# A change to a kernel

A Trainium2 kernel in Tile. Each change is traced through the code before it is run; then its result is given, and at the end why.

## The inputs

From the reference program:

~~~python
kernel_name = 'mk_decoder_preln_d1_seqx_r8_5eba38'
~~~

The reference program's inputs, by name, type and shape:

~~~text
x: float32 [2, 256, 512]
ctx_4096: float32 [2, 512, 512]
L0_attn_norm_w: float32 [512]
L0_attn_in_proj_w: float32 [18560, 512]
L0_attn_conv_w: float32 [10240, 4]
L0_attn_conv_b: float32 [10240]
L0_attn_dt_bias: float32 [128]
L0_attn_A_log: float32 [128]
L0_attn_Dp: float32 [128]
L0_attn_gnorm_w: float32 [8192]
L0_attn_out_proj_w: float32 [512, 8192]
L0_xattn_x1_scale: float32 [1]
L0_xattn_x1_zp: float32 [1]
L0_xattn_x2_scale: float32 [1]
L0_xattn_x2_zp: float32 [1]
L0_ffn_W: float32 [512, 512]
L0_ffn_b: float32 [512]
L0_ffn_A: float32 [512, 32]
L0_ffn_Bmat: float32 [32, 512]
L0_ffn_LiMEs: float32 [8, 32]
~~~

## The kernel

This version passes the check below.

~~~python
from contextlib import ExitStack
import concourse.bass as bass
import concourse.tile as tile
from concourse import bass_isa, mybir
from concourse._compat import with_exitstack
F32 = mybir.dt.float32
AF = mybir.ActivationFunctionType
ALU = mybir.AluOpType
AX = mybir.AxisListType
PSUM = bass.MemoryType.PSUM
P = 128
NB = 2
NT = 4
T = NT * P
S = T // NB
D = 512
KD = D // P
NG = 8
GJ = 8
HD = 64
DI = NG * GJ * P
NE = 8
RANK = 32
NA = T // 2
NR = T + NB * P
WARMUP = 20
ROUND = 12582912.0
GATE0, HID0, B0, C0, DT0 = 0, 64, 128, 136, 144
def power(nc, pool, var, n, name):
    r0 = pool.tile([P, n], F32, tag="rs_r0", name=f"r0_{name}")
    ex = pool.tile([P, n], F32, tag="rs_ex", name=f"ex_{name}")
    nc.gpsimd.memset(ex[:], -0.5)
    nc.gpsimd.tensor_tensor(r0[:], var, ex[:], ALU.pow)
    return r0
def newton(engine, pool, out, r0, var, n, name):
    t0 = pool.tile([P, n], F32, tag="rs_t0", name=f"t0_{name}")
    engine.tensor_tensor(t0[:], r0[:], r0[:], ALU.mult)
    engine.tensor_tensor(t0[:], t0[:], var, ALU.mult)
    engine.tensor_scalar(t0[:], t0[:], -0.5, 1.5, ALU.mult, ALU.add)
    engine.tensor_tensor(out, r0[:], t0[:], ALU.mult)
@with_exitstack
def kernel_body(
    ctx: ExitStack,
    tc: tile.TileContext,
    x: bass.AP,
    ctx_kv: bass.AP,
    norm_w: bass.AP,
    in_w: bass.AP,
    conv_w: bass.AP,
    conv_b: bass.AP,
    dt_bias: bass.AP,
    a_log: bass.AP,
    d_skip: bass.AP,
    gnorm_w: bass.AP,
    out_w: bass.AP,
    x1_scale: bass.AP,
    x1_zp: bass.AP,
    x2_scale: bass.AP,
    x2_zp: bass.AP,
    ffn_w: bass.AP,
    ffn_b: bass.AP,
    ffn_a: bass.AP,
    ffn_bm: bass.AP,
    limes: bass.AP,
    limes_t: bass.AP,
    out: bass.AP,
):
    nc = tc.nc
    manual = {mybir.EngineType.PE, mybir.EngineType.Pool, mybir.EngineType.DVE, mybir.EngineType.Activation}
    ctx.enter_context(tc.manual_schedule(engines=manual))
    const = ctx.enter_context(tc.tile_pool(name="const", bufs=1))
    wpool = ctx.enter_context(tc.tile_pool(name="weights", bufs=4))
    small = ctx.enter_context(tc.tile_pool(name="small", bufs=2))
    acc = const.tile([P, NT, D], F32, name="acc")
    nc.scalar.preload_act_table_set("natural_log_exp_and_others")
    for t in range(NT):
        nc.sync.dma_start(out=acc[:, t, :], in_=x[t * P : (t + 1) * P, :])
    ones = const.tile([P, P], F32, name="ones")
    ramp = const.tile([P, P], F32, name="ramp")
    ident = const.tile([P, P], F32, name="ident")
    nw = const.tile([P, KD], F32, name="nw")
    nc.sync.dma_start(out=nw[:], in_=norm_w)
    dtb = const.tile([P, 1], F32, name="dtb")
    alog = const.tile([P, 1], F32, name="alog")
    cw = const.tile([P, 80, 4], F32, name="cw")
    cb = const.tile([P, 80], F32, name="cb")
    ncw = const.tile([P, NG, 4], F32, name="ncw")
    gw = const.tile([P, NG * GJ], F32, name="gw")
    dsk = const.tile([P, NG * GJ], F32, name="dsk")
    sc = const.tile([P, 4], F32, name="sc")
    rsc = const.tile([P, 4], F32, name="rsc")
    hT = const.tile([P, KD, T], F32, name="hT")
    dt = const.tile([P, NT, P], F32, name="dt")
    dram = ctx.enter_context(tc.tile_pool(name="scratch", bufs=1, space=bass.MemoryType.DRAM))
    decays = dram.tile([P, NR], F32, name="decays")
    kvq = dram.tile([NB * 2, P, 2, D], F32, name="kvq")
    main = ctx.enter_context(ExitStack())
    ps_y = main.enter_context(tc.tile_pool(name="ps_y", bufs=1, space=PSUM))
    ps_misc = main.enter_context(tc.tile_pool(name="ps_misc", bufs=1, space=PSUM))
    ps_seed = main.enter_context(tc.tile_pool(name="ps_seed", bufs=1, space=PSUM))
    ps_out = main.enter_context(tc.tile_pool(name="ps_out", bufs=1, space=PSUM))
    pool = main.enter_context(tc.tile_pool(name="main", bufs=2))
    proj = ctx.enter_context(ExitStack())
    ps_proj = proj.enter_context(tc.tile_pool(name="ps_proj", bufs=2, space=PSUM))
    seed = ps_seed.tile([P, T], F32, tag="seed", name="seed")
    nc.vector.memset(ones[:], 1.0)
    nc.vector.tensor_tensor_scan(ramp[:], ones[:], ones[:], 0.0, ALU.mult, ALU.add)
    rowno = ps_misc.tile([P, P], F32, tag="misc", name="rowno")
    nc.tensor.matmul(rowno[:], ramp[0:1, :], ones[0:1, :], start=True, stop=True)
    nc.vector.tensor_tensor(ident[:], rowno[:], ramp[:], ALU.is_equal)
    warmup = ps_out.tile([P, P], F32, tag="po", name="warmup")
    for n in range(WARMUP):
        nc.tensor.matmul(warmup[:], ones[:], ones[:], start=True, stop=True)
    with ExitStack() as first:
        pro = first.enter_context(tc.tile_pool(name="pro", bufs=1))
        wdt = pool.tile([P, KD, P], F32, tag="conv", name="wdt")
        nc.sync.dma_start(out=wdt[:], in_=in_w[DT0])
        for to, of in ((dtb, dt_bias.rearrange("(h o) -> h o", o=1)), (alog, a_log.rearrange("(h o) -> h o", o=1))):
            nc.sync.dma_start(out=to[:], in_=of)
        mv = small.tile([P, NT, 2], F32, name="mv", bufs=1)
        for t in range(NT):
            st = pro.tile([P, 6], F32, tag="st", name=f"st_{t}", bufs=2)
            nc.vector.bn_stats(st[:], acc[:, t, :])
            nc.vector.bn_aggr(mv[:, t, :], st[:])
        both = pro.tile([P, NT], F32, name="both")
        nc.vector.tensor_scalar(both[:], mv[:, :, 1], 1.0 + 1e-5, 1e-10, ALU.mult, ALU.add)
        rboth = pro.tile([P, NT], F32, name="rboth")
        r0 = pro.tile([P, NT], F32, name="r0_both")
        nc.scalar.activation(r0[:], both[:], AF.Ln)
        nc.scalar.activation(r0[:], r0[:], AF.Exp, scale=-0.5)
        newton(nc.vector, small, rboth[:], r0, both[:], NT, "both")
        xh = [wpool.tile([P, 2, D], F32, tag="w", name=f"xh_{n}") for n in range(2)]
        pts = []
        for b in range(NB):
            for t in range(2):
                tt = 2 * b + t
                nc.vector.tensor_scalar(
                    xh[b][:, t, :], acc[:, tt, :], mv[:, tt, 0:1], rboth[:, tt : tt + 1], ALU.subtract, ALU.mult
                )
            if b == 0:
                halves = [
                    ps.tile([P, 2, S], F32, tag=tag, name=f"pt_0_{tag}")[:]
                    for ps, tag in ((ps_misc, "misc"), (ps_y, "py"))
                ]
            else:
                halves = [
                    ps_proj.tile([P, 2, S], F32, tag=tag, name=f"pt_1_{tag}")[:] for tag in "xy"
                ]
            pts.append(halves)
            for k in range(KD):
                for t in range(2):
                    nc.tensor.transpose(
                        halves[k // 2][:, k % 2, t * P : (t + 1) * P], xh[b][:, t, k * P : (k + 1) * P], ident[:]
                    )
        pdt = ps_out.tile([P, T], F32, tag="po", name="pdt")
        for b in range(NB):
            batch = slice(b * S, (b + 1) * S)
            nc.vector.tensor_tensor(
                hT[:, 0:2, batch], pts[b][0], nw[:, 0:2].unsqueeze(2).to_broadcast([P, 2, S]), ALU.mult
            )
            for k in range(2, KD):
                nc.scalar.mul(hT[:, k, batch], pts[b][1][:, k - 2, :], nw[:, k : k + 1])
            for k in range(KD):
                nc.tensor.matmul(pdt[:, batch], wdt[:, k, :], hT[:, k, batch], start=(k == 0), stop=(k == KD - 1))
        nega = pro.tile([P, 1], F32, name="nega")
        nc.scalar.activation(nega[:], alog[:], AF.Exp)
        nc.vector.tensor_scalar(nega[:], nega[:], -1.0, None, ALU.mult)
        soft0, soft1, soft2 = (
            wpool.tile([P, 4 * T], F32, tag="wo", name=f"soft_{n}", bufs=3) for n in range(3)
        )
        e, v, u, lg = (soft0[:, n * T : (n + 1) * T] for n in range(4))
        within, dth, across = soft1[:, 0:T], soft1[:, T : 2 * T], soft2[:, 0 : NB * P]
        nc.scalar.activation(e, pdt[:], AF.Abs, bias=dtb[:])
        nc.scalar.activation(e, e, AF.Exp, scale=-1.0)
        nc.vector.tensor_scalar(v, pdt[:], dtb[:], 0.0, ALU.add, ALU.max)
        nc.vector.tensor_scalar(u, e, 1.0, None, ALU.add)
        nc.scalar.activation(lg, u, AF.Ln)
        nc.vector.scalar_tensor_tensor(u, u, 1.0, e, ALU.subtract, ALU.subtract)
        nc.vector.tensor_tensor(v, v, u, ALU.subtract)
        nc.vector.tensor_tensor(dth, v, lg, ALU.add)
        nc.scalar.activation(within, dth, AF.Exp, scale=nega[:])
        zeros = pro.tile([P, P], F32, name="zeros")
        nc.gpsimd.memset(zeros[:], 0.0)
        for b in range(NB):
            nc.vector.tensor_tensor_scan(
                across[:, b * P : (b + 1) * P],
                within[:, (2 * b + 1) * P : (2 * b + 2) * P],
                zeros[:],
                1.0,
                ALU.mult,
                ALU.add,
            )
        nc.vector.memset(within.rearrange("h (t i) -> h t i", i=P)[:, :, 0:1], 0.0)
        nc.sync.dma_start(out=decays[:, T:NR], in_=across)
        nc.sync.dma_start(out=decays[:, 0:T], in_=within)
    def dt_by_tokens():
        ptd = ps_y.tile([P, NT, P], F32, tag="py", name="ptd")
        for t in range(NT):
            nc.tensor.transpose(ptd[:, t, :], dth[:, t * P : (t + 1) * P], ident[:])
        nc.vector.tensor_copy(dt[:], ptd[:])
    res = {}
    def residual(n):
        if n == 0:
            res["var"] = small.tile([P, NT], F32, name="vare", bufs=1)
            nc.vector.tensor_scalar(res["var"][:], mv[:, :, 1], 1e-5, None, ALU.add)
            res["r0"] = power(nc, small, res["var"][:], NT, "l0")
        elif n == 1:
            res["rstd"] = small.tile([P, NT], F32, name="rstd_l0", bufs=1)
            newton(nc.gpsimd, small, res["rstd"][:], res["r0"], res["var"][:], NT, "l0")
        else:
            t = n - 2
            x1 = pool.tile([P, D], F32, tag="conv", name=f"x1_{t}")
            nc.vector.tensor_scalar(
                x1[:], acc[:, t, :], mv[:, t, 0:1], res["rstd"][:, t : t + 1], ALU.subtract, ALU.mult
            )
            nc.gpsimd.tensor_tensor(acc[:, t, :], acc[:, t, :], x1[:], ALU.add)
    def quantise(n):
        b, m = divmod(n, 2)
        w = wpool.tile([P, 2, D], F32, tag="w", name=f"kvin_{n}")
        nc.sync.dma_start(
            out=w[:], in_=ctx_kv[b, 2 * m * P : (2 * m + 2) * P].rearrange("(k p) n -> p k n", p=P)
        )
        yield
        nc.scalar.activation(w[:], w[:], AF.Relu, bias=sc[:, 3:4], scale=rsc[:, 2:3])
        yield
        nc.vector.tensor_scalar(w[:], w[:], 255.0, ROUND, ALU.min, ALU.add)
        nc.vector.tensor_scalar(w[:], w[:], ROUND, sc[:, 3:4], ALU.subtract, ALU.subtract)
        nc.sync.dma_start(out=kvq[n], in_=w[:])
        yield
    loads = []
    lo, hi = slice(0, KD // 2), slice(KD // 2, KD)
    h00, h10, h11 = hT[:, lo, 0:S], hT[:, hi, 0:S], hT[:, hi, S:T]
    h01 = hT[:, lo, S:T]
    hs = const.tile([P, 4, KD // 2, S], F32, name="hs")
    t1, t2, t3, t4 = (hs[:, n] for n in range(4))
    def sum_inputs():
        nc.gpsimd.tensor_tensor(t1, h00, h01, ALU.subtract)
        nc.gpsimd.tensor_tensor(t2, h11, t1, ALU.add)
        nc.gpsimd.tensor_tensor(t3, h11, h01, ALU.subtract)
        nc.gpsimd.tensor_tensor(t4, t2, h10, ALU.subtract)
    def project(pp, w):
        for k in range(KD):
            nc.tensor.matmul(pp, w[:, k, :], hT[:, k, :], start=(k == 0), stop=(k == KD - 1))
    def multiply(out, w, h, clear=False):
        for k in range(KD // 2):
            nc.tensor.matmul(out, w[:, k, :], h[:, k, :], start=clear and k == 0, stop=(k == KD // 2 - 1), skip_group_check=True)
    def by_batch(ap):
        return ap.rearrange("p (b s) -> p b s", b=NB)
    class Conv:
        def __init__(self, dst, pvs, w, c, name):
            self.dst, self.w = dst, w
            self.a = pool.tile([P, T], F32, tag="conv", name=f"conv_{name}")
            av, n = by_batch(self.a[:]), NB // len(pvs)
            self.parts = [(av[:, i * n : (i + 1) * n], pv) for i, pv in enumerate(pvs)]
            for a, pv in self.parts:
                nc.scalar.activation(a, pv, AF.Identity, bias=cb[:, c : c + 1], scale=w[:, 3:4])
        def finish(self):
            for d in range(1, 4):
                for a, pv in self.parts:
                    nc.vector.scalar_tensor_tensor(
                        a[:, :, d:], pv[:, :, : S - d], self.w[:, 3 - d : 4 - d], a[:, :, d:], ALU.mult, ALU.add
                    )
            nc.scalar.activation(self.dst, self.a[:], AF.Silu)
    class Tile:
        def __init__(self, c):
            self.c, self.name, self.plain = c, f"{c}", c <= GJ
            self.rows = HID0 + c, GATE0 + c
            self.lT, self.mT = [], []
    class State:
        def __init__(self, g):
            self.g, self.name, self.plain = g, f"bc_{g}", g <= 1
            self.rows = B0 + g, C0 + g
    def load(z):
        z.w = wpool.tile([P, 2, KD, P], F32, tag="w", name=f"w_{z.name}")
        for n, r in enumerate(z.rows):
            nc.sync.dma_start(out=z.w[:, n], in_=in_w[r])
        if isinstance(z, Tile):
            z.dec = load_decays(z.c)
    def sum_weights(z):
        if not z.plain:
            a11, a12, a21, a22 = (z.w[:, r, h, :] for r in range(2) for h in (lo, hi))
            s = pool.tile([P, 3, KD // 2, P], F32, tag="ws", name=f"ws_{z.name}")
            s1, s2, s4 = (s[:, n] for n in range(3))
            s3 = a21
            nc.gpsimd.tensor_tensor(s1, a21, a22, ALU.add)
            nc.gpsimd.tensor_tensor(s2, s1, a11, ALU.add)
            nc.gpsimd.tensor_tensor(s3, a21, a11, ALU.add)
            nc.gpsimd.tensor_tensor(s4, s2, a12, ALU.add)
            z.a11, z.a12, z.a22, z.s1, z.s2, z.s3, z.s4 = a11, a12, a22, s1, s2, s3, s4
    def begin(z):
        if isinstance(z, State) and z.plain:
            c = ps_out.tile([P, T], F32, tag="po", name=f"c_{z.g}")
            if z.g == 0:
                b = ps_misc.tile([P, T], F32, tag="misc", name="b_0")
            else:
                b = ps_proj.tile([P, T], F32, tag="x", name=f"b_{z.g}")
            z.xy = b[:], c[:]
        else:
            z.xy = [ps_proj.tile([P, T], F32, tag=n, name=f"{n}_{z.name}")[:] for n in "xy"]
        if z.plain:
            for n in range(2):
                project(z.xy[n], z.w[:, n])
            return
        z.h0, z.h1, z.g0, z.all = (z.xy[n][:, half] for n in range(2) for half in (slice(0, S), slice(S, T)))
        multiply(z.g0, z.s3, t3, clear=True)
        multiply(z.all, z.s2, t2)
        multiply(z.h0, z.a11, h00, clear=True)
        multiply(z.h1, z.s1, t1)
    def copy_first(z):
        if not z.plain:
            z.first = pool.tile([P, 2, S], F32, tag="first", name=f"first_{z.name}", bufs=1)
            nc.scalar.copy(z.first[:, 1], z.g0)
            nc.scalar.copy(z.first[:, 0], z.h0)
    def sum_begun(z):
        if not z.plain:
            z.g1 = pool.tile([P, S], F32, tag="g1", name=f"g1_{z.name}")[:]
            u = pool.tile([P, S], F32, tag="u", name=f"u_{z.name}", bufs=1)
            nc.vector.tensor_tensor(u[:], z.all, z.first[:, 0], ALU.subtract)
            nc.vector.tensor_tensor(z.h1, z.h1, u[:], ALU.subtract)
            nc.vector.tensor_tensor(z.g1, z.h1, z.first[:, 1], ALU.add)
            nc.vector.tensor_tensor(z.g0, z.g0, u[:], ALU.subtract)
    def complete(z):
        if not z.plain:
            multiply(z.h0, z.a12, h10)
            multiply(z.h1, z.s4, h11)
            multiply(z.g0, z.a22, t4)
    def start_conv(z):
        if isinstance(z, Tile):
            z.hid = pool.tile([P, T], F32, tag="hid", name=f"hid_{z.c}", bufs=3)
            z.convs = [Conv(z.hid[:], [by_batch(z.xy[0])], cw[:, z.c], z.c, f"h_{z.c}")]
            return
        g = z.g
        z.sT = [pool.tile([P, T], F32, tag=f"{n}T", name=f"{n}T_{g}", bufs=1) for n in "bc"]
        z.convs = [Conv(z.sT[0][:], [by_batch(z.xy[0])], cw[:, 64 + g], 64 + g, f"b_{g}")]
        if z.plain:
            pvs, w = [by_batch(z.xy[1])], cw[:, 72 + g]
        else:
            pvs, w = [a.unsqueeze(1) for a in (z.g0, z.g1)], ncw[:, g]
        z.convs.append(Conv(z.sT[1][:], pvs, w, 72 + g, f"c_{g}"))
    def gates(z, half):
        if half == 0:
            z.gate = pool.tile([P, T], F32, tag="gate", name=f"gate_{z.c}", bufs=3)
        cols = slice(half * S, (half + 1) * S)
        if not z.plain:
            nc.scalar.activation(z.gate[:, cols], (z.g0, z.g1)[half], AF.Silu, scale=-1.0)
        elif half == 0:
            nc.scalar.activation(z.gate[:], z.xy[1], AF.Silu)
    def inside(g, bT, cT):
        pcb = ps_misc.tile([P, NT, P], F32, tag="misc", name=f"pcb_{g}")
        for t in range(NT):
            tok = slice(t * P, (t + 1) * P)
            nc.tensor.matmul(pcb[:, t, :], bT[:, tok], cT[:, tok], start=True, stop=True)
        inner = pool.tile([P, NT + NB, P], F32, tag="inner", name=f"inner_{g}")
        nc.scalar.copy(inner[:, 0:NT, :], pcb[:])
        return inner
    def between(g, bT, cT, inner, bank):
        ps, tag = bank
        pcr = ps.tile([P, NB, P], F32, tag=tag, name=f"pcr_{g}")
        for b in range(NB):
            tok0 = slice(b * S, b * S + P)
            tok1 = slice(b * S + P, (b + 1) * S)
            nc.tensor.matmul(pcr[:, b, :], bT[:, tok0], cT[:, tok1], start=True, stop=True)
        nc.scalar.copy(inner[:, NT : NT + NB, :], pcr[:])
    def load_decays(c):
        decs = []
        for n in range(2):
            dec = pool.tile([P, NR], F32, tag="dec", name=f"dec_{c}_{n}", bufs=5)
            loads.append(
                nc.sync.dma_start(out=dec[:], in_=decays[2 * c + n].partition_broadcast(P))
            )
            decs.append(dec)
        return decs
    def by_tokens(z, bank):
        c = z.c
        ps, tag = ((ps_misc, "misc"), (ps_y, "py"))[bank]
        pht = ps.tile([P, NT, 2, HD], F32, tag=tag, name=f"pht_{c}")
        for t in range(NT):
            nc.tensor.transpose(
                pht[:, t].rearrange("p h d -> p (h d)"), z.hid[:, t * P : (t + 1) * P], ident[:]
            )
        z.hc = pool.tile([P, NT, 2, HD], F32, tag="hc", name=f"hc_{c}", bufs=2)
        for t in range(NT):
            for n in range(2):
                h = 2 * c + n
                nc.scalar.mul(z.hc[:, t, n], pht[:, t, n], dt[:, t, h : h + 1])
    def decayed(z, n):
        dec = z.dec[n]
        lT = pool.tile([P, NT + NB, P], F32, tag="lT", name=f"lT_{z.c}_{n}", bufs=3)
        nc.vector.tensor_tensor_scan(
            lT[:, 0:NT, :].rearrange("p t i -> p (t i)"), dec[:, 0:T], seed[:], 0.0, ALU.mult, ALU.add
        )
        nc.vector.tensor_tensor_scan(
            lT[:, 0:NT, :].rearrange("p t i -> p (t i)"), dec[:, 0:T], seed[:], 0.0, ALU.mult, ALU.add
        )
        for b in range(NB):
            nc.scalar.mul(lT[:, NT + b, :], dec[:, T + b * P : T + (b + 1) * P], lT[:, 2 * b, P - 1 : P])
        z.lT.append(lT)
    def weighted(z, n, inner):
        m = pool.tile([P, NT + NB, P], F32, tag="mT", name=f"mT_{z.c}_{n}", bufs=6)
        nc.gpsimd.tensor_tensor(m[:], z.lT[n][:], inner[:], ALU.mult)
        z.mT.append(m)
    def heads(z):
        ps, tag = ((ps_y, "py"), (ps_misc, "misc"))[z.c % 2]
        z.py = ps.tile([P, T], F32, tag=tag, name=f"py_{z.c}")
        for b in range(NB):
            t, x = 2 * b, NT + b
            for s, part in enumerate((slice(t, x + 1, x - t), slice(t + 1, t + 2))):
                for n in range(2):
                    nc.tensor.matmul(
                        z.py[n * HD : (n + 1) * HD, b * S + s * P : (b + 1) * S],
                        z.hc[:, 2 * b + s, n, :],
                        z.mT[n][:, part, :],
                        start=(s == 0),
                        stop=(s == 1),
                    )
    def gated(z, sqsum, yw):
        c, hid, gate, py = z.c, z.hid, z.gate, z.py
        y = pool.tile([P, T], F32, tag="y", name=f"y_{c}", bufs=1)
        nc.vector.scalar_tensor_tensor(
            py[:], hid[:], dsk[:, c : c + 1], py[:], ALU.mult, ALU.add
        )
        nc.vector.tensor_tensor(y[:], py[:], gate[:], ALU.mult)
        if c % GJ == 0:
            nc.scalar.activation(sqsum[:], y[:], AF.Square)
        else:
            sq = pool.tile([P, T], F32, tag="sq", name=f"sq_{c}", bufs=1)
            nc.scalar.activation(sq[:], y[:], AF.Square)
            nc.gpsimd.tensor_tensor(sqsum[:], sqsum[:], sq[:], ALU.add)
        nc.scalar.mul(yw, y[:], gw[:, c : c + 1])
    def norm(o):
        g = o.g
        pss = ps_y.tile([P, NT, P], F32, tag="py", name=f"pss_{g}")
        for t in range(NT):
            nc.tensor.transpose(pss[:, t, :], o.sqsum[:, t * P : (t + 1) * P], ident[:])
        var = small.tile([P, NT], F32, tag="var", name=f"var_{g}")
        nc.vector.tensor_reduce(var[:], pss[:], AX.X, ALU.add)
        nc.vector.tensor_scalar(var[:], var[:], 1.0 / (GJ * P), 1e-5, ALU.mult, ALU.add)
        o.rstd = small.tile([P, NT], F32, tag="rstd", name=f"rstd_{g}")
        newton(nc.gpsimd, small, o.rstd[:], power(nc, small, var[:], NT, f"g{g}"), var[:], NT, f"g{g}")
    class Out:
        def __init__(self, g):
            self.g, self.plain = g, g == NG - 1
            self.yw, self.wo, self.s1, self.t1, self.banks = [], [], [], [], []
    def new_yw(o):
        o.yw.append(pool.tile([P, 2, T], F32, tag="yw", name=f"yw_{o.g}_{len(o.yw)}", bufs=8))
    def left(o, r, h):
        return [w[:, h, r * S : (r + 1) * S] for w in o.yw]
    def right(o, h, n):
        cols = slice(n * (D // 2), (n + 1) * (D // 2))
        return [w[:, i, h, cols] for w in o.wo for i in range(2)]
    def load_wo(o):
        for m in range(2):
            w = wpool.tile([P, 2, 2, D], F32, tag="wo", name=f"wo_{o.g}_{m}", bufs=3)
            r0 = (o.g * GJ + 4 * m) * P
            nc.sync.dma_start(
                out=w[:], in_=out_w[r0 : r0 + 4 * P].rearrange("(i h p) o -> p i h o", p=P, h=2)
            )
            o.wo.append(w)
    def sum_s1s3(o, k):
        w = o.yw[k]
        s1 = pool.tile([P, S], F32, tag="s1", name=f"s1_{o.g}_{k}", bufs=5)
        nc.gpsimd.tensor_tensor(s1[:], w[:, 0, S:T], w[:, 1, S:T], ALU.add)
        nc.gpsimd.tensor_tensor(w[:, 0, S:T], w[:, 0, 0:S], w[:, 0, S:T], ALU.subtract)
        o.s1.append(s1[:])
    def sum_s2(o, k):
        w = o.yw[k]
        nc.gpsimd.tensor_tensor(w[:, 0, 0:S], o.s1[k], w[:, 0, 0:S], ALU.subtract)
    def sum_s4(o, k):
        w = o.yw[k]
        nc.gpsimd.tensor_tensor(w[:, 1, 0:S], w[:, 1, 0:S], w[:, 0, 0:S], ALU.subtract)
    def sum_t1(o, m):
        w = o.wo[m]
        t1 = pool.tile([P, 2, S], F32, tag="t1", name=f"t1_{o.g}_{m}")
        nc.gpsimd.tensor_tensor(t1[:], w[:, :, 0, S:D], w[:, :, 0, 0:S], ALU.subtract)
        o.t1.append(t1)
    def sum_t2(o, m):
        w = o.wo[m]
        nc.gpsimd.tensor_tensor(w[:, :, 0, 0:S], w[:, :, 1, S:D], o.t1[m][:], ALU.subtract)
    def sum_t3(o, m):
        w = o.wo[m]
        nc.gpsimd.tensor_tensor(w[:, :, 0, S:D], w[:, :, 1, S:D], w[:, :, 0, S:D], ALU.subtract)
    def sum_t4(o, m):
        w = o.wo[m]
        nc.gpsimd.tensor_tensor(w[:, :, 1, 0:S], w[:, :, 0, 0:S], w[:, :, 1, 0:S], ALU.subtract)
    usual_sums = {
        -4: [(sum_s1s3, 0)],
        -2: [(sum_s1s3, 1)],
        0: [(sum_s1s3, 2)],
        2: [(sum_s1s3, 3), (sum_t1, 0), (sum_t1, 1)],
        3: [(sum_s2, 0), (sum_s2, 1), (sum_s2, 2), (sum_s2, 3), (sum_t2, 0), (sum_t2, 1)],
        4: [(sum_t3, 0), (sum_t3, 1)],
        5: [(sum_s4, 0), (sum_s4, 1), (sum_s4, 2), (sum_s4, 3)],
        6: [(sum_t4, 0), (sum_t4, 1)],
    }
    last_sums = {n + (n >= 4): of for n, of in usual_sums.items()}
    turns_of_sums = [usual_sums] * (NG - 2) + [last_sums]
    def block(o, lhs, rhs, name, split):
        o.po = ps_out.tile([P, 2, S], F32, tag="po", name=f"{name}_{o.g}")
        for t in range(2):
            if t == split:
                yield
            for k in range(GJ // 2):
                nc.tensor.matmul(
                    o.po[:, t, :], lhs[k][:, t * P : (t + 1) * P], rhs[k], start=(k == 0), stop=(k == GJ // 2 - 1)
                )
    def add_block(o, r, n):
        cols = slice(n * (D // 2), (n + 1) * (D // 2))
        for t in range(2):
            tt = 2 * r + t
            nc.vector.scalar_tensor_tensor(
                acc[:, tt, cols], o.po[:, t, :], o.rstd[:, tt : tt + 1], acc[:, tt, cols], ALU.mult, ALU.add
            )
    def seventh(o, m, split):
        sub, add = ALU.subtract, ALU.add
        early = o.g == NG - 2
        split = 1 if split else None
        if m == 0:
            yield from block(o, left(o, 0, 0), right(o, 0, 0), "m1", split)
            o.u = pool.tile([P, 2, S], F32, tag="ou", name=f"ou_{o.g}", bufs=1)
            nc.scalar.copy(o.u[:], o.po[:])
        elif m == 1:
            yield from block(o, left(o, 0, 1), right(o, 1, 0), "m2", split)
            nc.vector.tensor_tensor(o.po[:], o.po[:], o.u[:], add)
            ends_of.append(lambda: add_block(o, 0, 0))
        elif m == 2:
            yield from block(o, left(o, 0, 0), right(o, 0, 0), "m6", split)
            nc.vector.tensor_tensor(o.u[:], o.po[:], o.u[:], add)
            if early:
                nc.vector.tensor_tensor(o.u4[:], o.u4[:], o.u[:], add)
        elif m == 3:
            yield from block(o, o.s1, [t[:, i] for t in o.t1 for i in range(2)], "m5", split)
            o.u4 = pool.tile([P, 2, S], F32, tag="ou4", name=f"ou4_{o.g}", bufs=1)
            if early:
                nc.scalar.copy(o.u4[:], o.po[:])
            else:
                nc.vector.tensor_tensor(o.u4[:], o.po[:], o.u[:], add)
        elif m == 4:
            yield from block(o, left(o, 1, 0), right(o, 0, 1), "m7", split)
            nc.vector.tensor_tensor(o.u[:], o.po[:], o.u[:], add)
            nc.vector.tensor_tensor(o.po[:], o.po[:], o.u4[:], add)
            add_block(o, 1, 1)
        elif m == 5:
            yield from block(o, left(o, 0, 1), right(o, 1, 1), "m3", split)
            nc.vector.tensor_tensor(o.po[:], o.po[:], o.u4[:], add)
            add_block(o, 0, 1)
        else:
            yield from block(o, left(o, 1, 1), right(o, 1, 0), "m4", split)
            nc.vector.tensor_tensor(o.po[:], o.u[:], o.po[:], sub)
            add_block(o, 1, 0)
    def project_out(o, t, tiles):
        for j in tiles:
            nc.tensor.matmul(
                o.banks[t],
                o.yw[j // 2][:, j % 2, t * P : (t + 1) * P],
                o.wo[j // 4][:, j // 2 % 2, j % 2, :],
                start=(j == 0),
                stop=(j == GJ - 1),
            )
    def add_out(o, t):
        nc.vector.scalar_tensor_tensor(
            acc[:, t, :], o.banks[t], o.rstd[:, t : t + 1], acc[:, t, :], ALU.mult, ALU.add
        )
    last = main.enter_context(tc.tile_pool(name="last", bufs=1))
    fa = last.tile([P, KD, RANK], F32, name="fa")
    lim = last.tile([NE, RANK], F32, name="lim")
    limT = last.tile([RANK, NE], F32, name="limT")
    fb8 = last.tile([P, NE], F32, name="fb8")
    s12 = last.tile([P, 1], F32, name="s12")
    mzp = last.tile([P, 1], F32, name="mzp")
    mhalf = last.tile([P, 1], F32, name="mhalf")
    warm = last.tile([P, 1], F32, name="warm")
    kv, ends = [], {}
    def load_small():
        for n, to in enumerate((gw,)):
            nc.sync.dma_start(out=to[:], in_=gnorm_w)
        for half in range(2):
            nc.sync.dma_start(
                out=dsk[half * HD : (half + 1) * HD, :], in_=d_skip[half].partition_broadcast(HD)
            )
        for n, a in enumerate((x1_scale, x1_zp, x2_scale, x2_zp)):
            nc.sync.dma_start(out=sc[:, n : n + 1], in_=a.partition_broadcast(P))
        nc.sync.dma_start(out=fa[:], in_=ffn_a.rearrange("(k p) r -> p k r", p=P))
        nc.sync.dma_start(out=lim[:], in_=limes)
        nc.sync.dma_start(out=limT[:], in_=limes_t)
        nc.sync.dma_start(out=fb8[:], in_=ffn_b[0:NE].partition_broadcast(P))
    def scales():
        nc.vector.tensor_scalar(ncw[:], cw[:, 72:80], -1.0, None, ALU.mult)
        nc.vector.reciprocal(rsc[:, 0:1], sc[:, 0:1])
        nc.vector.reciprocal(rsc[:, 2:3], sc[:, 2:3])
        nc.vector.tensor_tensor(s12[:], sc[:, 0:1], sc[:, 2:3], ALU.mult)
        nc.gpsimd.memset(mhalf[:], -0.5)
    def load_last():
        fbm = pool.tile([P, D], F32, tag="cT", name="fbm", bufs=1)
        ends["fbm"] = fbm
        nc.sync.dma_start(out=fbm[0:RANK, :], in_=ffn_bm)
        nc.sync.dma_start(out=fbm[RANK : RANK + 1, :], in_=ffn_b.rearrange("(o d) -> o d", o=1))
        for n in range(2 * NB):
            w = wpool.tile([P, 2, D], F32, tag="w", name=f"kv_{n}")
            nc.sync.dma_start(out=w[:], in_=kvq[n])
            kv.append(w)
        ends["wf"] = wpool.tile([P, KD, D], F32, tag="wo", name="wf", bufs=3)
        nc.sync.dma_start(out=ends["wf"][:], in_=ffn_w.rearrange("(k p) o -> p k o", p=P))
    class Rows:
        def __init__(self, t):
            self.t, self.acc = t, acc[:, t, :]
        def stats(self, name):
            t = self.t
            st = small.tile([P, 6], F32, tag="t_st", name=f"st_{name}_{t}")
            nc.vector.bn_stats(st[:], self.acc)
            self.mv = small.tile([P, 2], F32, tag="t_mv", name=f"mv_{name}_{t}", bufs=4)
            nc.vector.bn_aggr(self.mv[:], st[:])
            self.var = small.tile([P, 1], F32, tag="t_var", name=f"var_{name}_{t}", bufs=4)
            nc.vector.tensor_scalar(self.var[:], self.mv[:, 1:2], 1e-5, None, ALU.add)
            self.r0 = small.tile([P, 1], F32, tag="t_r0", name=f"r0_{name}_{t}", bufs=4)
            nc.gpsimd.tensor_tensor(self.r0[:], self.var[:], mhalf[:], ALU.pow)
        def scaled(self, name, scale):
            t = self.t
            t0 = small.tile([P, 1], F32, tag="t_t0", name=f"t0_{name}_{t}")
            nc.vector.scalar_tensor_tensor(t0[:], self.r0[:], self.r0[:], self.var[:], ALU.mult, ALU.mult)
            nc.vector.tensor_scalar(t0[:], t0[:], -0.5, 1.5, ALU.mult, ALU.add)
            r = small.tile([P, 1], F32, tag="t_r", name=f"r_{name}_{t}")
            if scale is None:
                nc.vector.tensor_tensor(r[:], self.r0[:], t0[:], ALU.mult)
            else:
                nc.vector.scalar_tensor_tensor(r[:], self.r0[:], t0[:], scale, ALU.mult, ALU.mult)
            self.x = pool.tile([P, D], F32, tag="hid", name=f"x_{name}_{t}", bufs=3)
            nc.vector.tensor_scalar(self.x[:], self.acc, self.mv[:, 0:1], r[:], ALU.subtract, ALU.mult)
        def quantise(self):
            x = self.x
            nc.scalar.activation(x[:], x[:], AF.Relu, bias=sc[:, 1:2])
            nc.vector.tensor_scalar(x[:], x[:], 255.0, ROUND, ALU.min, ALU.add)
            nc.vector.tensor_scalar(x[:], x[:], ROUND, sc[:, 1:2], ALU.subtract, ALU.subtract)
        def transpose(self, name, tag, bufs):
            ps, bank = ((ps_misc, "misc"), (ps_y, "py"))[self.t % 2]
            self.pt = ps.tile([P, KD, P], F32, tag=bank, name=f"pt_{name}_{self.t}")
            for k in range(KD):
                nc.tensor.transpose(self.pt[:, k, :], self.x[:, k * P : (k + 1) * P], ident[:])
            self.xT = pool.tile([P, KD, P], F32, tag=tag, name=f"xT_{name}_{self.t}", bufs=bufs)
            nc.scalar.copy(self.xT[:], self.pt[:])
        def product(self, bank, of, stop=True, ks=range(KD)):
            for k in ks:
                nc.tensor.matmul(bank, self.xT[:, k, :], of(k), start=(k == 0), stop=(stop and k == KD - 1))
    rows = [Rows(t) for t in range(NT)]
    def bank(name):
        return ends["ps"].tile([P, T], F32, tag="bank", name=name)[:]
    def context(t):
        rows[t].pq = bank(f"pq_{t}")
        rows[t].product(rows[t].pq, lambda k: kv[2 * (t // 2) + k // 2][:, k % 2, :])
    def add_context(t):
        nc.vector.scalar_tensor_tensor(acc[:, t, :], rows[t].pq, s12[:], acc[:, t, :], ALU.mult, ALU.add)
    sel = last.tile([P, 2, NB, NE], F32, name="sel")
    def odd(ap):
        return ap.rearrange("p (a two) -> p a two", two=2)[:, :, 1]
    def begin_select():
        ends["pa"] = ps_seed.tile([P, 2, NB, NE], F32, tag="seed", name="pa")
        ends["zT"] = pool.tile([P, T], F32, tag="sqsum", name="zT", bufs=1)
        ends["zp"] = pool.tile([P, T], F32, tag="bT", name="zp", bufs=1)
        nc.gpsimd.memset(ends["zp"][RANK : RANK + 1, :], 1.0)
    def select(t):
        xT, pa, zT, wf = rows[t].xT, ends["pa"], ends["zT"], ends["wf"]
        pz = ps_out.tile([RANK, P], F32, tag="po", name=f"pz_{t}")
        tok = slice(t * P, (t + 1) * P)
        for k in range(KD):
            nc.tensor.matmul(pz[:], fa[:, k, :], xT[:, k, :], start=(k == 0), stop=(k == KD - 1))
        nc.scalar.copy(zT[0:RANK, tok], pz[:])
        b, half = divmod(t, 2)
        part = slice(half * HD, (half + 1) * HD)
        for k in range(KD):
            nc.tensor.matmul(
                pa[part, 0, b, :], odd(xT[:, k, :]), wf[:, k, 0:NE], start=(k == 0), stop=(k == KD - 1)
            )
    def select_delta(t):
        b, half = divmod(t, 2)
        part = slice(half * HD, (half + 1) * HD)
        tok = slice(t * P, (t + 1) * P)
        nc.tensor.matmul(
            ends["pa"][part, 1, b, :], odd(ends["zT"][0:RANK, tok]), limT[:], start=True, stop=True
        )
    def feed_forward(t, ks=range(KD)):
        if ks[0] == 0:
            rows[t].pf = bank(f"pf_{t}")
        rows[t].product(rows[t].pf, lambda k: ends["wf"][:, k, :], stop=False, ks=ks)
    def weights_of_experts():
        pa = ends["pa"]
        nc.vector.tensor_tensor(
            sel[:, 0], pa[:, 0], fb8[:].unsqueeze(1).to_broadcast([P, NB, NE]), ALU.add
        )
        nc.vector.tensor_copy(sel[:, 1], pa[:, 1])
        mx = last.tile([P, 2], F32, name="mx")
        nc.vector.tensor_reduce(mx[:], sel[:], AX.XY, ALU.max, apply_absolute_value=True)
        mall = last.tile([P, 2], F32, name="mall")
        nc.gpsimd.partition_all_reduce(mall[:], mx[:], P, bass_isa.ReduceOp.max)
        nc.vector.tensor_scalar(mall[:], mall[:], 1e-6, None, ALU.max)
        nc.vector.reciprocal(mall[:], mall[:])
        lo = last.tile([P, NB, NE], F32, name="lo")
        nc.vector.tensor_scalar(lo[:], sel[:, 0], mall[:, 0:1], None, ALU.mult)
        nc.vector.scalar_tensor_tensor(lo[:], sel[:, 1], mall[:, 1:2], lo[:], ALU.mult, ALU.add)
        def each(ap):
            return ap.unsqueeze(2).to_broadcast([P, NB, NE])
        red = last.tile([P, NB], F32, name="red")
        nc.vector.tensor_reduce(red[:], lo[:], AX.X, ALU.max)
        nc.vector.tensor_tensor(lo[:], lo[:], each(red[:]), ALU.subtract)
        nc.scalar.activation(lo[:], lo[:], AF.Exp, scale=0.5)
        nc.vector.tensor_reduce(red[:], lo[:], AX.X, ALU.add)
        nc.vector.reciprocal(red[:], red[:])
        nc.vector.tensor_tensor(lo[:], lo[:], each(red[:]), ALU.mult)
        top = last.tile([P, NB, NE], F32, name="top")
        for b in range(NB):
            nc.vector.max(top[:, b, :], lo[:, b, :])
        mk = last.tile([P, NB, NE], F32, name="mk")
        nc.vector.tensor_tensor(mk[:], lo[:], each(top[:, :, 1]), ALU.subtract)
        nc.scalar.activation(mk[:], mk[:], AF.Exp, scale=-2.0)
        nc.vector.tensor_scalar(mk[:], mk[:], 1.0, None, ALU.add)
        nc.vector.reciprocal(mk[:], mk[:])
        nc.vector.tensor_tensor(lo[:], lo[:], mk[:], ALU.mult)
        nc.vector.tensor_reduce(red[:], lo[:], AX.X, ALU.add)
        nc.vector.tensor_scalar(red[:], red[:], 1e-9, None, ALU.add)
        nc.vector.reciprocal(red[:], red[:])
        nc.vector.tensor_tensor(lo[:], lo[:], each(red[:]), ALU.mult)
        return lo
    def experts(lo):
        zT, zp, fbm = (ends[n] for n in ("zT", "zp", "fbm"))
        pwT = ps_misc.tile([NE, NA], F32, tag="misc", name="pwT")
        for b in range(NB):
            nc.tensor.matmul(pwT[:, b * P : (b + 1) * P], lo[:, b, :], ident[:], start=True, stop=True)
        feed_forward(3, range(1, 2))
        wT = last.tile([NE, NA], F32, name="wT")
        nc.vector.tensor_copy(wT[:], pwT[:])
        pmx = ps_y.tile([RANK, NA], F32, tag="py", name="pmx")
        nc.tensor.matmul(pmx[:], lim[:], wT[:], start=True, stop=True)
        feed_forward(3, range(2, KD))
        nc.vector.scalar_tensor_tensor(
            zp[0:RANK, :].rearrange("r (a two) -> r a two", two=2),
            zT[0:RANK, :].rearrange("r (a two) -> r a two", two=2),
            0.5,
            pmx[:].unsqueeze(2).to_broadcast([RANK, NA, 2]),
            ALU.mult,
            ALU.mult,
        )
        for t in range(NT):
            pf = rows[t].pf
            nc.tensor.matmul(pf, zp[0 : RANK + 1, t * P : (t + 1) * P], fbm[0 : RANK + 1, :], start=False, stop=True)
        for t in range(NT):
            pf = rows[t].pf
            out_t = pool.tile([P, D], F32, tag="lT", name=f"out_{t}", bufs=3)
            nc.vector.tensor_tensor(out_t[:], acc[:, t, :], pf, ALU.add)
            nc.sync.dma_start(out=out[t * P : (t + 1) * P, :], in_=out_t[:])
    outs = [Out(g) for g in range(NG)]
    ends_of = []
    def finish(pair):
        for z in pair:
            heads(z)
        for z in pair:
            g, j = divmod(z.c, GJ)
            o = outs[g]
            if j == 0:
                o.sqsum = pool.tile([P, T], F32, tag="sqsum", name=f"sqsum_{g}", bufs=1)
            if j % 2 == 0:
                new_yw(o)
            gated(z, o.sqsum, o.yw[-1][:, j % 2, :])
    GT = GJ + 1
    BC = GJ // 2
    order = []
    for g in range(NG):
        for q in range(GT):
            if q != BC:
                order.append((g, q, Tile(g * GJ + q - (q > BC))))
            elif g + 1 < NG:
                order.append((g, q, State(g + 1)))
    order += [(NG, q, None) for q in range(2)]
    usual = {1: (0, 0), 2: (1, 1), 4: (2, 0), 5: (3, 0), 6: (4, 0), 7: (5, 0), 8: (6, 1)}
    turns = [usual] * (NG - 2) + [{1: (0, 0), 2: (1, 0), 3: (3, 0), 5: (2, 0), 6: (4, 0), 7: (5, 0), 8: (6, 0)}]
    going = []
    inner = {}
    last_o = outs[NG - 1]
    def products_of_state(g, q):
        if g < NG and q == GT - 2:
            inner[g] = inside(g, *state.sT)
        if g < NG and q == GT - 1:
            between(g, *state.sT, inner[g], (ps_misc, "misc"))
    pair = []
    sum_inputs()
    load(order[0][2])
    state = State(0)
    load(state)
    nc.sync.dma_start(out=cw[:], in_=conv_w)
    nc.sync.dma_start(out=cb[:], in_=conv_b)
    load_small()
    for s, (g, q, z) in enumerate(order):
        z1, z2 = (order[s - n][2] if s >= n else None for n in (1, 2))
        tile1 = isinstance(z1, Tile)
        c = g * GJ + q - (q > BC) if q != BC or g == NG else None
        if z:
            begin(z)
        if order[min(s + 1, len(order) - 1)][2]:
            load(order[s + 1][2])
            sum_weights(order[s + 1][2])
        while ends_of:
            ends_of.pop()()
        n, part = divmod(s - GJ, GT)
        if 0 <= n < 2 * NB and part <= 2:
            if part == 0:
                part_of_context = quantise(n)
            next(part_of_context)
        if z1:
            start_conv(z1)
        if tile1:
            gates(z1, 0)
        if z:
            copy_first(z)
        if g > 0:
            products_of_state(g + 1, q)
        if tile1 and s > 1:
            decayed(z1, 0)
            weighted(z1, 0, inner[z1.c // GJ])
        if s == 1:
            state.convs[1].finish()
        if z1:
            if tile1:
                gates(z1, 1)
            z1.convs[0].finish()
        if q == 2 and 0 < g < NG:
            norm(outs[g - 1])
        if z:
            sum_begun(z)
        if z1 and not tile1:
            z1.convs[1].finish()
            state = z1
        for o, turn in ((outs[g] if g < NG else None, q - GT), (outs[g - 1], q)):
            if o and 0 <= o.g <= g and not o.plain:
                for stage, n in turns_of_sums[o.g].get(turn, ()):
                    stage(o, n)
        if tile1 and s > 1:
            decayed(z1, 1)
            weighted(z1, 1, inner[z1.c // GJ])
        if s == 1:
            inner[0] = inside(0, *state.sT)
            between(0, *state.sT, inner[0], (ps_y, "py"))
            nc.vector.tensor_copy(
                seed[:].rearrange("p (t i) -> p t i", t=NT), ident[:].unsqueeze(1).to_broadcast([P, NT, P])
            )
            for n in range(2):
                decayed(z1, n)
            for n in range(2):
                weighted(z1, n, inner[0])
        if g == 0:
            products_of_state(1, q)
        if g == NG and q == 0 or 0 < g < NG and q == 1:
            with tc.issue_after(loads[7].ins):
                load_wo(outs[g - 1])
        for n in (1, 2):
            turn = q + (n - 1) * GT
            if 0 <= g - n < NG - 1 and turn in turns[g - n]:
                going.append(seventh(outs[g - n], *turns[g - n][turn]))
        if going and next(going[0], True):
            going.pop()
        if g == NG and q == 0:
            proj.close()
            ends["ps"] = main.enter_context(tc.tile_pool(name="ps_tail", bufs=4, space=PSUM))
            last_o.banks.append(ps_out.tile([P, T], F32, tag="po", name="po_0")[:])
            project_out(last_o, 0, range(6))
        elif g == NG:
            last_o.banks += [bank(f"po_{t}") for t in range(1, NT)]
            project_out(last_o, 1, range(6))
            project_out(last_o, 2, range(2))
        if s == 0:
            begin(state)
            start_conv(state)
            state.convs[0].finish()
            dt_by_tokens()
        if isinstance(z2, Tile):
            pair.append(z2)
        done = len(pair) == 2 or len(pair) == 1 and q < 2 and g > 0
        if done:
            finish(pair)
            pair = []
        if z:
            complete(z)
        if tile1:
            by_tokens(z1, int(done))
        if 2 <= s < 2 + 2 + NT:
            residual(s - 2)
        if s == 1:
            scales()
        if isinstance(z, Tile) and z.c == NG * GJ - 1:
            load_last()
    project_out(last_o, 0, range(6, 7))
    project_out(last_o, 2, range(2, 6))
    norm(last_o)
    project_out(last_o, 0, range(7, GJ))
    add_out(last_o, 0)
    rows[0].stats("l1")
    project_out(last_o, 1, range(6, GJ))
    add_out(last_o, 1)
    rows[1].stats("l1")
    for t in range(2):
        rows[t].scaled("l1", rsc[:, 0:1])
    for t in range(2):
        rows[t].quantise()
    project_out(last_o, 2, range(6, GJ))
    add_out(last_o, 2)
    rows[2].stats("l1")
    project_out(last_o, 3, range(GJ))
    add_out(last_o, 3)
    rows[3].stats("l1")
    for t in range(2):
        rows[t].transpose("l1", "hc", 2)
    for t in range(2, NT):
        rows[t].scaled("l1", rsc[:, 0:1])
    for t in range(2, NT):
        rows[t].quantise()
    context(0)
    add_context(0)
    rows[0].stats("l2")
    context(1)
    add_context(1)
    rows[1].stats("l2")
    begin_select()
    for t in range(2):
        rows[t].scaled("l2", None)
    for t in range(2, NT):
        rows[t].transpose("l1", "hc", 2)
    context(2)
    add_context(2)
    rows[2].stats("l2")
    rows[2].scaled("l2", None)
    for t in range(2):
        rows[t].transpose("l2", "dec", 5)
    context(3)
    nc.scalar.activation(warm[:], rows[1].mv[:, 1:2], AF.Exp, scale=-1.0)
    add_context(3)
    rows[3].stats("l2")
    rows[3].scaled("l2", None)
    for t in range(2):
        select(t)
    feed_forward(0)
    for t in range(2):
        select_delta(t)
    for t in range(2, NT):
        rows[t].transpose("l2", "dec", 5)
    feed_forward(1, range(2))
    for t in range(2, NT):
        select(t)
    for t in range(2, NT):
        select_delta(t)
    lo = weights_of_experts()
    feed_forward(1, range(2, KD))
    feed_forward(2)
    feed_forward(3, range(1))
    experts(lo)
def kernel(**inputs):
    import numpy as np
    import concourse.bacc as bacc
    from concourse.bass_utils import run_bass_kernel_spmd
    a = {k: np.asarray(v) for k, v in inputs.items()}
    by_channel = {
        "norm_w": a["L0_attn_norm_w"].reshape(-1, P).T,
        "conv_w": a["L0_attn_conv_w"].reshape(-1, P, 4).transpose(1, 0, 2),
        "conv_b": a["L0_attn_conv_b"].reshape(-1, P).T,
        "gnorm_w": a["L0_attn_gnorm_w"].reshape(-1, P).T,
    }
    operands = [
        ("x", a["x"].reshape(T, D)),
        ("ctx_kv", a["ctx_4096"]),
        ("norm_w", by_channel["norm_w"]),
        ("in_w", a["L0_attn_in_proj_w"].reshape(-1, P, KD, P).transpose(0, 3, 2, 1)),
        ("conv_w", by_channel["conv_w"]),
        ("conv_b", by_channel["conv_b"]),
        ("dt_bias", a["L0_attn_dt_bias"]),
        ("a_log", a["L0_attn_A_log"]),
        ("d_skip", a["L0_attn_Dp"].reshape(-1, 2).T),
        ("gnorm_w", by_channel["gnorm_w"]),
        ("out_w", a["L0_attn_out_proj_w"].T),
        ("x1_scale", a["L0_xattn_x1_scale"]),
        ("x1_zp", a["L0_xattn_x1_zp"]),
        ("x2_scale", a["L0_xattn_x2_scale"]),
        ("x2_zp", a["L0_xattn_x2_zp"]),
        ("ffn_w", a["L0_ffn_W"].T),
        ("ffn_b", a["L0_ffn_b"]),
        ("ffn_a", a["L0_ffn_A"]),
        ("ffn_bm", a["L0_ffn_Bmat"]),
        ("limes", a["L0_ffn_LiMEs"]),
        ("limes_t", a["L0_ffn_LiMEs"].T),
    ]
    nc = bacc.Bacc("TRN2", target_bir_lowering=False, num_devices=1)
    arrays, args = {}, []
    for name, v in operands:
        v = np.ascontiguousarray(v)
        arrays[f"in_{name}"] = v
        args.append(
            nc.dram_tensor(f"in_{name}", v.shape, mybir.dt.from_np(v.dtype), kind="ExternalInput").ap()
        )
    args.append(nc.dram_tensor("out_0", (T, D), F32, kind="ExternalOutput").ap())
    with tile.TileContext(nc) as tc:
        kernel_body(tc, *args)
    r = run_bass_kernel_spmd(nc, [arrays], core_ids=[0])
    return r.results[0]["out_0"].reshape(NB, S, D)
~~~

## The check

Each version is built for the chip and then run in the instruction-level simulator with its race detector on. The run must end, and the outputs must be finite and agree with the reference within bounds. A version can fail by a data race, a semaphore race, a deadlock, NaN or inf, wrong values, a read of memory that it has not written, or a refusal by the build. The simulator fills memory that was never written with NaN and refuses most reads of bytes that still belong to an earlier tile. Tile gives a tile its slot at its first write; tiles of one tag take their slots in the order in which the code first writes them, while other ready work may be reordered; a deadlock over slots is found when the kernel is built. The race detector takes semaphore waits and drains, with what follows from them, as order. Queue order serves between TensorE's matmuls and transposes, except in the row-tile case below; on another engine it does not order a compute instruction's write after an earlier compute instruction's read, whatever the distance. It also counts as data races, when nothing orders them, two engines on one PSUM bank and 32-partition quadrant, reads included; two matmuls from different row tiles of one tiling mode into one bank and quadrant; and two Pool instructions in which different Q7 cores both read or both write the same 16 partitions, the cores being counted from each operand's start partition. A wait on an engine's compute instruction covers its earlier compute instructions. Most reads of SBUF or PSUM bytes last written under another tensor's name are refused, padding included.

## Change 1, to the kernel above

~~~diff
--- before.py
+++ after.py
@@ -378,6 +378,9 @@
             nc.tensor.transpose(
                 pht[:, t].rearrange("p h d -> p (h d)"), z.hid[:, t * P : (t + 1) * P], ident[:]
             )
+        z.pht = pht
+    def times_dt(z):
+        c, pht = z.c, z.pht
         z.hc = pool.tile([P, NT, 2, HD], F32, tag="hc", name=f"hc_{c}", bufs=2)
         for t in range(NT):
             for n in range(2):
@@ -813,6 +816,8 @@
         if tile1 and s > 1:
             decayed(z1, 0)
             weighted(z1, 0, inner[z1.c // GJ])
+        if isinstance(z2, Tile):
+            times_dt(z2)
         if s == 1:
             state.convs[1].finish()
         if z1:
~~~

### Trace

1. Diff, in order.
   - Hunk 1: `by_tokens` now ends after its transposes, with `z.pht = pht`. The tile is [P, 4, 2, 64] F32, 2 KiB, one full bank, tag "misc" or "py", each pool with bufs=1. The new `times_dt(z)` makes tile `hc` (bufs=2) and issues the eight `nc.scalar.mul` reads of `pht`.
   - Hunk 2: `times_dt(z2)` is called in the main loop after `decayed(z1, 0)` / `weighted(z1, 0, ...)` and before the `convs[0].finish()` of that step.

2. Is `z.pht` set before it is used? `by_tokens(z1, ...)` at step s runs for `order[s-1]`, and at step s+1 the same object is `z2`. Tile 0 is transposed at s=1 and read at s=2. The last tile (7, q=8) is transposed at (8,0) and read at (8,1). Each tile gets exactly one `times_dt`, so names and indices close.

3. Is `hc` ready for `heads`? `finish(pair)` comes later in the same step than `times_dt(z2)`, and its pair ends in `z2`. Two `hc` slots hold tiles 0 and 1 at s=3, whose heads are issued there. Tile 2's `hc` is first written at s=4, after those heads. It closes. The operands stay legal: ScalarE may read PSUM, and `dt` is written at s=0.

4. Which bank does each `pht` take? It is `int(done)`. For 0 < g < 7, with `z2` = (g, q-2):
   - q=0 and q=1 have one tile and `q < 2`, so done, "py".
   - q=2 has one tile, not done, "misc"; q=3 done, "py"; q=4 "misc".
   - q=5 is done, but `z1` is a State, so there is no `by_tokens`.
   - q=6 has `z2` a State and an empty pair, not done, "misc".
   - q=7 has one tile, not done, "misc"; q=8 done, "py".

   Each now stays live from the end of its step to the middle of the next.

5. Who else takes these slots in that interval? At q=2, `norm` takes "py" while the q=1 `pht` was in "py", but `norm` is coded after `times_dt(z2)`, so it closes. `heads` takes both banks, also after `times_dt`. At s=1, `inside` and `between` precede the first `by_tokens`. At g=0, `products_of_state(1, q)` is coded under `if g == 0:` after the new call, so q=7 and q=8 close in that group.

6. What about g > 0? There `if g > 0: products_of_state(g + 1, q)` is coded before `decayed(z1, 0)`, hence before `times_dt(z2)`. Take g=1, q=7, s=16. At s=15 (q=6), `z1` is tile 8+5-1 = 12, and its `pht_12` went to "misc". At s=16, `2 < NG and q == GT - 2` holds, so `inside(2, ...)` makes `pcb_2`, tag "misc", with four matmuls writing it. The only "misc" slot belongs to `pht_12`, whose eight reads have not been issued.

7. Could those reads run first anyway? `manual_schedule(engines=manual)` names PE, Pool, DVE and Activation, so the code's order stands on each. On Activation, `nc.scalar.copy(inner[:, 0:NT, :], pcb[:])` is issued inside `inside`, ahead of the `nc.scalar.mul` lines of `times_dt`. The Trainium skill's PSUM page describes the ScalarE queue as strict FIFO, so the multiplications cannot pass the copy. The cycle is:
   - the first matmul into `pcb_2` needs the release of `pht_12`;
   - that release needs the multiplications by `dt`;
   - they stand behind the copy out of `pcb_2`;
   - that copy needs the matmuls.

   Nothing outside the cycle frees the slot, since the pool has one buffer.

8. Does the same recur? At q=8 with g=1, `between(2, ...)` makes `pcr_2` in "misc" while `pht_13` from q=7 is still unread, and `nc.scalar.copy(inner[:, NT : NT + NB, :], pcr[:])` again precedes the multiplications. Both recur for g up to 6. At g=7, `g + 1 < NG` fails and neither tile is made.

9. Would this show as stale bytes or a race instead? The slot is not handed over until all accessors of `pht_12` are done, so `pcb_2` cannot overwrite it; the wait is what never ends. No earlier fault appears in groups 0 and 1: bank use there passes in steps 3 to 5, and no space is added. The forecast is a slot deadlock between `pht_12` and `pcb_2`, found while the kernel is built and certain on the fixed order.

Verdict before the run: it deadlocks (chance of passing: 3 in 100).

### Result

The version deadlocked.

~~~text
DeadlockException: Deadlock detected!
Tile wo_1_1_1953 (needed by I-1954, InstDMACopy from kernel.py::458) is waiting for a slot of tag 'wo' of pool 'weights' (bufs=3); all of that tag's slots are held by wo_0_0_1019, wo_0_1_1021, wo_1_0_1951.
Tile dec_15_1_1580 (needed by I-1581, InstDMACopy from kernel.py::369) is waiting for a slot of tag 'dec' of pool 'main' (bufs=5); all of that tag's slots are held by dec_13_0_1382, dec_13_1_1384, dec_14_0_1497, dec_14_1_1499, dec_15_0_1578.
Tile w_17_1791 (needed by I-1792, InstDMACopy from kernel.py::276) is waiting for a slot of tag 'w' of pool 'weights' (bufs=4); all of that tag's slots are held by kvin_1_1684, w_14_1494, w_15_1575, w_16_1672.
Tile pcb_2_1595 (needed by I-1596, InstMatmult from kernel.py::352) is waiting for a slot of tag 'misc' of pool 'ps_misc' (bufs=1); all of that tag's slots are held by pht_12_1560.
If the tiles on a line above must be live at the same time, raise bufs= for their tag or give some of them another tag.
  line 999, in kernel: with tile.TileContext(nc) as tc:
~~~

## Trying a fix

Step 6 already found this fault: the message's `pcb_2_1595`, needed by I-1596 at line 352, waits for the one `misc` slot held by `pht_12_1560`. Moving `times_dt(z2)` ahead of the early `products_of_state` also mends the `pcr_2` case of step 8.

~~~diff
--- before.py
+++ after.py
@@ -812,4 +812,6 @@
         if z:
             copy_first(z)
+        if isinstance(z2, Tile):
+            times_dt(z2)
         if g > 0:
             products_of_state(g + 1, q)
@@ -817,6 +819,4 @@
             decayed(z1, 0)
             weighted(z1, 0, inner[z1.c // GJ])
-        if isinstance(z2, Tile):
-            times_dt(z2)
         if s == 1:
             state.convs[1].finish()
~~~

Every read of a `pht` now precedes the next writer of its bank in code order, among them `pcb` and `pcr` at q=7 and q=8, `pss` at q=2, the `py` tiles of `heads`, and the next `pht`. The two `hc` slots still suffice, since each pair's heads are issued before a third first write. No space is added and the multiplications stay one step late. The remaining risk is a fault that the deadlock hid, which the order of accesses makes unlikely. Chance of passing: 93 in 100.

The patched version passed the check.

The run confirms that the patched order builds and gives right values; it ran only in the simulator, not on a chip. The patch cures the fault for the check and keeps the multiplications one step after their transposes. It gives up their place behind `decayed(z1, 0)`: on Activation they now stand ahead of its `nc.scalar.mul` lines and of the copies out of `pcb` and `pcr`. The printed code shows no other place to mend.

## Why change 1 failed

The rule, from the code and the message, is that the slot of a bufs=1 tag passes on only after its holder's last reader, and that reader must not stand behind work that waits for the new tile, here the new tile's reader, on an engine whose order is fixed. Before the change, `by_tokens` issued the multiplications itself, ahead of the next step's `inside` and `between`, and that protected these lines.

On a chip. The build stops while the instructions are being ordered, so no program exists and nothing reaches a chip.

The trace in hindsight. The forecast of a deadlock was right. Steps 6 and 7 decided it, with the two tiles and the Activation copy that closes the cycle. The bank table of step 4 recounts correctly, q=6 and q=7 "misc" included. Step 8's second place is not reached in the failing build; the patched version lacks it, since `times_dt(z2)` precedes `between` in code.

To carry over. When the reads of a PSUM tile in a bufs=1 tag are moved to a later step under a manual schedule, list each new tile of that tag coded before the moved reads, and check whether its own writer or reader, or other work that waits for them, sits ahead of the moved reads, or of work that those reads need, on one engine. Include calls made only in some groups or turns, here `products_of_state` for g > 0.
